# A change to a kernel

A Trainium2 kernel in raw Bass. Each change is traced through the code before it is run; then its result is given, and at the end why.

## The kernel

This version passes the check below. Parts that the changes do not touch are left out, as marked.

~~~python
import concourse.bass as bass
from concourse import mybir
from contextlib import ExitStack
def attention_layers(nc, x, ctx_nat, ctx_tr, self_mask, ctx_mask, front, dec, out):
    f32, i32 = mybir.dt.float32, mybir.dt.int32
    ALU, ACT, AX = mybir.AluOpType, mybir.ActivationFunctionType, mybir.AxisListType
    ds = bass.ds
    B, S, E = x.shape
    _, S2, C = ctx_nat.shape
    L, _, HDIM = dec["sa_q"].shape
    P = 128
    EK = E // P
    D = 64
    H = HDIM // D
    HC = HDIM // P
    FC = dec["ff_w1"].shape[2] // P
    NB = 2
    PAIRS = B // NB
    T2 = NB * S
    KJ = 3
    KR = S2 // KJ
    G = 4
    GB = H // G
    SG = NB * GB
    NH = NB * H
    V2 = HDIM // 512
    FRONT_SCALE = float(E) ** -0.5
# ... lines 28 to 34 stand in the diff
    Q_END = CA_OUT + 1 + HC // 2
    FF_OUT = Q_END + FC // 2
    SA_LAG, CA_LAG = 3, 4
# ... lines 38 to 48 stand in the diff
            self.part, self.it, self.n = part, it, {}
        def base(self, name):
            if self.part == FRONT_LOOP:
                return self.it * FRONT[name]
            if self.part == START:
                return PAIRS * FRONT[name]
            return PAIRS * FRONT[name] + BETWEEN.get(name, 0) + self.it * MAIN[name]
        def at(self, name, k):
            return self.base(name) + k
        def emptied(self, name, k):
            return self.base(name) + k + 1
        def next(self, name):
            self.n[name] = self.n.get(name, 0) + 1
            return self.n[name] - 1
        def check(self):
            want = (FRONT, BETWEEN, MAIN)[self.part]
            for name, n in self.n.items():
                assert n == want[name], (name, n, want[name])
    scope = ExitStack()
    with scope:
        def sb(name, shape, dt=f32):
            return scope.enter_context(nc.sbuf_tensor(name, shape, dt))
        def sem(name):
            return scope.enter_context(nc.semaphore(name))
# ... lines 73 to 75 left out
        masked = sb("masked", [S, 1])
        t_all = sb("t_all", [S, B, E])
        ctxT = sb("ctxT", [P, B * S2])
        ctxN = sb("ctxN", [KR, NB, KJ, C])
        w_q = sb("w_q", [P, EK, HDIM])
        w_kv = sb("w_kv", [P, EK, 2 * HDIM])
        w_o = sb("w_o", [P, HC, E])
# ... lines 83 to 85 left out
        c_o = sb("c_o", [P, HC, E])
        f_1 = sb("f_1", [P, EK, FC * P])
        f_2 = sb("f_2", [P, FC, E])
        f_b1 = sb("f_b1", [P, FC])
        norm = sb("norm", [P, 2, EK])
        pre = sb("pre", [P, 2, EK])
        o_bias = sb("o_bias", [S, 3, E])
        tw = sb("tw", [S, NB, E])
        tn = sb("tn", [S, NB, E])
        stats = sb("stats", [S, NB, 6])
# ... lines 96 to 98 left out
        tnT = sb("tnT", [P, EK, T2])
        tnT_next = sb("tnT_next", [P, EK, T2])
        k_diag = sb("k_diag", [P, HC, 2, T2])
# ... lines 102 to 104 left out
        oT = sb("oT", [P, HC, T2])
        qT = oT
        qcT = sb("qcT", [P, H, T2])
        cT = qcT
        hT = qcT[:, 0:FC, :]
        raw = sb("raw", [S, RAWS, S2])
        prob = sb("prob", [KR, PROBS, G * S])
        probT = sb("probT", [KR, 2, KJ, G * S])
        negmax = sb("negmax", [P, G * SG + NH])
        total = sb("total", [P, G * SG + NH])
        rtotal = sb("rtotal", [P, G * SG + NH])
        smask = sb("smask", [S, NB, S], i32)
        smask0 = sb("smask0", [S, NB, S], i32)
        cmask = sb("cmask", [P, NB, S2], i32)
# ... lines 119 to 132 left out
        banks = {n: scope.enter_context(nc.psum_tensor(n, [P, 512], f32))
                 for n in ("proj0", "proj1", "score0", "score1", "tr0", "tr1", "sum0", "sum1")}
        ready = {n: sem(f"{n}_ready") for n in banks}
        taken = {n: sem(f"{n}_taken") for n in banks if "score" not in n}
        setup_ids = sem("setup_ids")
        setup_done = sem("setup_done")
# ... lines 139 to 146 stand in the diff
        dve_step = sem("dve_step")
        pool_step = sem("pool_step")
        passed = sem("passed")
# ... lines 150 to 153 left out
        negmax_ready = sem("negmax_ready")
        exp_ready = sem("exp_ready")
        rtotal_ready = sem("rtotal_ready")
        prob_ready = sem("prob_ready")
# ... lines 158 to 162 left out
        def _(sp):
            def spread(a, rows):
                return a.partition_broadcast(rows)
            def load_pair_x(p):
                sp.dma_start(tw[:, :, :], x[ds(p * NB, NB)].rearrange("b s e -> s b e")).then_inc(x_loaded, 16)
                sp.dma_start(cmask[:, :, :], ctx_mask[ds(p * NB, NB)].partition_broadcast(P)).then_inc(x_loaded, 16)
# ... lines 169 to 177 stand in the diff
                sp.dma_start(w_q[:, :, :], chunks(dec["sa_q"], l)).then_inc(loaded["w_q"], 16)
                sp.dma_start(w_kv[:, :, :], chunks(dec["sa_kv"], l)).then_inc(loaded["w_kv"], 16)
            def load_w_o(l):
                sp.dma_start(w_o[:, :, :], chunks(dec["sa_ow"], l)).then_inc(loaded["w_o"], 16)
            def load_ca(l):
                sp.dma_start(c_q[:, :, :], chunks(dec["ca_q"], l)).then_inc(loaded["c_q"], 16)
                sp.dma_start(c_kT[:, :, :], chunks(dec["ca_kT"], l)).then_inc(loaded["c_kT"], 16)
                values = dec["ca_kv"][ds(l, 1), :, HDIM:2 * HDIM].rearrange("o c (h t d) -> c (o h) t d", t=2, d=D)
# ... lines 186 to 220 left out
            with sp.Fori(1, PAIRS) as p:
                sp.wait_ge(front_done, p)
                load_pair_x(p)
# ... lines 224 to 233 stand in the diff
                with sp.Fori(1, PAIRS) as p:
                    next_pair(Place(MAIN_LOOP, l * PAIRS + p - 1), p)
# ... lines 236 to 241 stand in the diff
                load_qkv(l + 1)
                at = Place(MAIN_LOOP, l * PAIRS + PAIRS - 1)
                sp.wait_ge(ready["proj1"], at.at("proj1", SA_OUT + 1))
                load_w_o(l + 1)
                next_pair(at, 0)
                load_ca(l + 1)
                sp.wait_ge(taken["proj1"], at.emptied("proj1", FF_OUT + 1))
                load_small(l + 1)
                load_ff(l + 1)
            with sp.Fori(0, L - 1) as l:
                layer(l, False)
            layer(L - 1, True)
            sp.wait_ge(taken["proj1"], Place(MAIN_LOOP, L * PAIRS).emptied("proj1", 0))
# ... lines 255 to 257 left out
        def _(pool):
# ... lines 259 to 281 left out
            with pool.Fori(0, PAIRS) as p:
                at = Place(FRONT_LOOP, p)
                pool.wait_ge(ready["proj0"], at.at("proj0", 1))
                add_bias(fbias[0:S, 0, :])
# ... lines 286 to 292 stand in the diff
                    pool.wait_ge(loaded["small"], (l + 1) * (16 * SMALL))
# ... lines 294 to 310 stand in the diff
            def fill(at, name):
                if name in taken:
                    pe.wait_ge(taken[name], at.emptied(name, at.next(name)))
# ... lines 314 to 342 stand in the diff
                at = Place(FRONT_LOOP, p)
                pe.wait_ge(x_loaded, (p + 1) * 32)
                pe.wait_ge(ctx_loaded, (p + 1) * 16)
                for n in range(3):
# ... lines 347 to 400 left out
                    else:
# ... lines 402 to 405 left out
                            for j in range(KJ):
                                ins = pe.matmul(o, probT[:, b, j, 0:S], fbias[0:KR, 2, :], start=False, stop=j == KJ - 1)
# ... lines 408 to 441 stand in the diff
                    next_layer = (it + 1) // PAIRS
                    at = Place(MAIN_LOOP, it)
                    def weights(name):
# ... lines 445 to 462 stand in the diff
                            pe.wait_ge(taken[f"tr{g % 2}"], at.emptied(f"tr{g % 2}", g // 2 + 1))
                            bank = fill(at, f"sum{g % 2}")
# ... lines 465 to 468 left out
                        if 0 <= t - SA_LAG < SG:
                            g = t - SA_LAG
                            pe.wait_ge(prob_ready, at.at("prob", g + 1))
                            bank = fill(at, f"tr{g % 2}")
                            for h in range(G):
# ... lines 474 to 488 stand in the diff
                            projected(at, f"sum{n % 2}", c_q, tnT, n)
# ... lines 490 to 496 stand in the diff
                    for t in range(NH + CA_LAG + SUM_LAG):
                        if t < NH:
# ... lines 499 to 519 left out
                        if 0 <= t - CA_LAG - SUM_LAG < NH and (t - CA_LAG - SUM_LAG) % G == G - 1:
                            g = (t - CA_LAG - SUM_LAG) // G
                            b = g // GB
                            for i in range(2):
                                pe.wait_ge(taken[f"tr{i}"], at.emptied(f"tr{i}", (SG + G * (g + 1)) // 2))
                            project(at, f"sum{g % 2}", [ctxN[:, b, j, :] for j in range(KJ)],
                                    [probT[:, g % 2, j, :] for j in range(KJ)])
# ... lines 527 to 545 stand in the diff
            def filled(at, name):
                act.wait_ge(ready[name], at.at(name, at.next(name) + 1))
                return banks[name]
# ... lines 549 to 552 left out
            def softmax_row(at, k, o, i, scale, col):
                act.wait_ge(negmax_ready, at.at("negmax", k + 1))
                act.activation(o, i, ACT.Exp, bias=negmax[0:S, col:col + 1], scale=scale,
                               accum_out=total[0:S, col:col + 1]).then_inc(exp_ready, 1)
            act.wait_ge(setup_done, 1)
            act.wait_ge(front_loaded, 16 * FRONT_DMAS)
            with act.Fori(0, PAIRS) as p:
                at = Place(FRONT_LOOP, p)
                for n in range(3):
# ... lines 562 to 568 left out
                    for b in range(NB):
                        if n != 1:
                            softmax_row(at, NB * n + b, prob[0:S, b, 0:S2], raw[:, b, :], -1.0, b)
                        else:
                            bank = banks[f"score{b}"]
                            act.wait_ge(negmax_ready, at.at("negmax", NB * n + b + 1))
                            for j in range(KJ):
                                ins = act.activation(prob[0:KR, b, j * S:(j + 1) * S], bank[0:KR, j * S:(j + 1) * S],
                                                     ACT.Exp, bias=negmax[0:KR, NB + KJ * b + j:NB + KJ * b + j + 1],
                                                     scale=FRONT_SCALE,
                                                     accum_out=total[0:KR, NB + KJ * b + j:NB + KJ * b + j + 1])
                            ins.then_inc(exp_ready, 1)
                    if n != 1:
                        bank = filled(at, "tr0")
                        copy(probT[:, 0, :, 0:S], bank[0:KR, 0:KJ * S].rearrange("p (j s) -> p j s", j=KJ))\
                            .then_inc(taken["tr0"], 1)
                    bank = filled(at, "sum0")
                    copy(fcT[:, 0:S], bank[:, 0:S]).then_inc(taken["sum0"], 1)
# ... lines 587 to 598 stand in the diff
                    ins = copy(o[h * D:(h + 1) * D, c, h, :], bank[h * D:(h + 1) * D, 0:T2])
                ins.then_inc(taken[name], 1)
# ... lines 601 to 603 left out
            def values(at):
                for b in range(NB):
                    chunk(at, v[:, b, 0:512], 512)
            def queries(at):
# ... lines 608 to 633 stand in the diff
                        if 0 <= t - SA_LAG - SUM_LAG < SG and (t - SA_LAG - SUM_LAG) % 2 == 0:
                            b, c = (t - SA_LAG - SUM_LAG) // GB, (t - SA_LAG - SUM_LAG) % GB * 2
                            bank = filled(at, "sum0")
                            for h in range(2):
                                r = slice(h * D, (h + 1) * D)
# ... lines 639 to 647 stand in the diff
                        if n >= 2:
                            chunk(at, qcT[:, 2 * n - 4:2 * n - 2, :].rearrange("p h t -> p (h t)"), 2 * T2)
                    for t in range(NH + CA_LAG + SUM_LAG):
# ... lines 651 to 657 stand in the diff
                                 bank[0:KR, 0:KJ * S].rearrange("p (j s) -> p j s", j=KJ)).then_inc(taken["tr0"], 1)
                        if t < NH:
# ... lines 660 to 668 left out
                        if KEY_STEPS.get(t, 1) % 2 == 0:
                            diagonal(at, "proj0", k_diag, KEY_STEPS[t])
                    for c in range(0, HC, 2):
# ... lines 672 to 680 stand in the diff
            def filled(at, name):
                dve.wait_ge(ready[name], at.at(name, at.next(name) + 1))
                return banks[name]
            def gate(s, value):
                dve.wait_ge(s, value)
                dve.sem_inc(passed, 1)
            def link(at, ins):
                ins.then_inc(dve_step, 1)
                gate(dve_step, at.at("dve", at.next("dve") + 1))
            def plus(o, i, bias):
                return dve.tensor_scalar(o, i, bias, None, ALU.add)
# ... lines 692 to 697 stand in the diff
                ins.then_inc(stats_ready, 1)
            def wait_rstd(at):
# ... lines 700 to 704 left out
            with dve.Fori(0, PAIRS) as p:
                at = Place(FRONT_LOOP, p)
                dve.wait_ge(x_loaded, (p + 1) * 32)
                for n in range(3):
# ... lines 709 to 713 left out
                    for b in range(NB):
                        if n != 1:
                            k = at.next(f"score{b}")
                            gate(ready[f"score{b}"], at.at(f"score{b}", k + 1))
                            dve.tensor_tensor_reduce(out=raw[:, b, :], in0=banks[f"score{b}"][0:S, 0:S2], in1=cbias[:, b, :],
                                                     scale=-FRONT_SCALE, scalar=3.4e38, op0=ALU.add, op1=ALU.min,
# ... lines 720 to 746 left out
                    dve.tensor_copy(fcT[:, S:T2], bank[:, 0:S]).then_inc(taken["sum1"], 1)
# ... lines 748 to 772 left out
            def normed(at, a):
                wait_rstd(at)
                for b in range(NB):
                    normalise(tn[:, b, :], a, b).then_inc(tn_ready, 1)
# ... lines 777 to 781 left out
            def chunk(at, o, n):
                bank = filled(at, "proj1")
# ... lines 784 to 793 stand in the diff
            for b in range(NB):
                values(at, b)
# ... lines 796 to 836 stand in the diff
                        if 0 <= t - SA_LAG - SUM_LAG < SG and (t - SA_LAG - SUM_LAG) % 2 == 1:
                            b, c = (t - SA_LAG - SUM_LAG) // GB, (t - SA_LAG - SUM_LAG) % GB * 2
                            bank = filled(at, "sum1")
                            for h in range(2):
                                r = slice(h * D, (h + 1) * D)
# ... lines 842 to 853 stand in the diff
                    for n in range(1, HC + 2, 2):
                        if n < HC:
# ... lines 856 to 858 left out
                    for t in range(NH + CA_LAG + SUM_LAG):
                        if t < NH:
                            name = f"score{t % 2}"
# ... lines 862 to 883 stand in the diff
                                            bank[0:KR, 0:KJ * S].rearrange("p (j s) -> p j s", j=KJ)).then_inc(taken["tr1"], 1)
                        if 0 <= t - CA_LAG - SUM_LAG < NH and (t - CA_LAG - SUM_LAG) % (2 * G) == 2 * G - 1:
# ... lines 886 to 888 left out
                            dve.tensor_copy(cT[:, h:h + G, b * S:(b + 1) * S],
                                            bank[:, 0:G * S].rearrange("p (h s) -> p h s", h=G)).then_inc(taken["sum1"], 1)
                        if KEY_STEPS.get(t, 0) % 2 == 1:
# ... lines 892 to 907 stand in the diff
_COLUMNS = ("bq", "bk", "bv", "ff_b1", "pre_g", "pre_b", "norm_g", "norm_b")
_FRONT = [["Wq", "bq", "Wk", "bk", "Wv", "bv", "Wo", "bo"], ["Wq", "bq", "Wk", "bk", "Wv", "bv", "gamma", "beta"],
# ... lines 910 to 938 left out
~~~

## The check

Each version is built for the chip and then run in the instruction-level simulator with its race detector on. The run must end, and the outputs must be finite and agree with the reference within bounds. A version can fail by a data race, a semaphore race, a deadlock, NaN or inf, wrong values, a read of memory that it has not written, or a refusal by the build. The simulator fills memory that was never written with NaN and refuses most reads of bytes that still belong to an earlier tile. The race detector takes semaphore waits and drains, with what follows from them, as order. Queue order serves between TensorE's matmuls and transposes, except in the row-tile case below; on another engine it does not order a compute instruction's write after an earlier compute instruction's read, whatever the distance. It also counts as data races, when nothing orders them, two engines on one PSUM bank and 32-partition quadrant, reads included; two matmuls from different row tiles of one tiling mode into one bank and quadrant; and two Pool instructions in which different Q7 cores both read or both write the same 16 partitions, the cores being counted from each operand's start partition. A wait on an engine's compute instruction covers its earlier compute instructions. Most reads of SBUF or PSUM bytes last written under another tensor's name are refused, padding included.

## Change 1, to the kernel above

~~~diff
--- before.py
+++ after.py
@@ -28,7 +28,7 @@
     SCALE = float(D) ** -0.5
     MASKED = -1.0e9 / SCALE
     FRONT = {"proj0": 14, "proj1": 14, "score0": 3, "score1": 3, "tr0": 2, "tr1": 2, "sum0": 3, "sum1": 3,
-             "stats": 1, "tn": 1, "resid": 2, "negmax": 3 * NB, "exp": 3 * NB, "prob": 3 * NB,
+             "stats": 1, "tn": 1, "resid": 2, "negmax": 3 * NB, "exp": 3 * NB, "prob": 3 * NB, "rtotal": 0,
              "dve": 4 * NB + 3, "pool": 1}
     SA_OUT = 0
     CA_OUT = 1 + V2 + 3 * HC // 2
@@ -38,11 +38,15 @@
     SUM_LAG = 2
     PROBS, RAWS = 8, 3
     KEY_STEPS = {(1 if c < HC // 2 else NH - HC // 2) + c: c for c in range(HC)}
-    MAIN = {"proj0": FF_OUT + 1, "proj1": FF_OUT + 1, "score0": (SG + NH) // 2, "score1": (SG + NH) // 2,
-            "tr0": (SG + NH) // 2, "tr1": (SG + NH) // 2, "sum0": SG + HC // 2, "sum1": SG + HC // 2,
+    EARLY = SA_LAG
+    EARLY_STEPS = (1, 4, 7)
+    SUM_Q = SG + 2
+    SUM_CA = SUM_Q + HC
+    MAIN = {"proj0": FF_OUT - 1, "proj1": FF_OUT + 1, "score0": (SG + NH) // 2, "score1": (SG + NH) // 2,
+            "tr0": (SG + NH) // 2, "tr1": (SG + NH) // 2, "sum0": SG + HC // 2 + 2, "sum1": SG + HC // 2 + 3,
             "stats": 3, "tn": 3 * NB, "resid": 3, "negmax": SG + NH, "exp": SG + NH,
-            "prob": SG + NH, "dve": 3 + 2 * SG + NH, "pool": 3}
-    BETWEEN = {"proj0": 1 + V2 + HC, "proj1": V2 + HC, "stats": 1, "tn": NB, "dve": 1, "pool": 1}
+            "prob": SG + NH, "rtotal": SG + NH, "dve": 3 + 2 * SG, "pool": 3}
+    BETWEEN = {"proj0": 1 + V2 + HC, "proj1": V2 + HC, "stats": 1, "tn": NB, "dve": 1 + 2 * EARLY, "pool": 1}
     FRONT_LOOP, START, MAIN_LOOP = range(3)
     class Place:
         def __init__(self, part, it=0):
@@ -139,8 +143,10 @@
         front_loaded = sem("front_loaded")
         x_loaded = sem("x_loaded")
         ctx_loaded = sem("ctx_loaded")
-        mask_loaded = sem("mask_loaded")
-        mask_used = sem("mask_used")
+        smask_loaded = sem("smask_loaded")
+        cmask_loaded = sem("cmask_loaded")
+        smask_used = sem("smask_used")
+        cmask_used = sem("cmask_used")
         front_done = sem("front_done")
         loaded = {n: sem(f"{n}_loaded") for n in
                   ("w_q", "w_kv", "w_o", "c_q", "c_kT", "c_v", "c_o", "f_1", "f_2", "small")}
@@ -169,9 +175,10 @@
             def load_pair_ctx(p):
                 sp.dma_start(ctxN[:, :, :, :], ctx_nat[ds(p * NB, NB)].rearrange("b (j r) c -> r b j c", r=KR))\
                     .then_inc(ctx_loaded, 16)
-            def load_pair_masks(p):
-                sp.dma_start(smask[:, :, :], self_mask[ds(p * NB, NB)].rearrange("b q k -> q b k")).then_inc(mask_loaded, 16)
-                sp.dma_start(cmask[:, :, :], ctx_mask[ds(p * NB, NB)].partition_broadcast(P)).then_inc(mask_loaded, 16)
+            def load_pair_smask(p):
+                sp.dma_start(smask[:, :, :], self_mask[ds(p * NB, NB)].rearrange("b q k -> q b k")).then_inc(smask_loaded, 16)
+            def load_pair_cmask(p):
+                sp.dma_start(cmask[:, :, :], ctx_mask[ds(p * NB, NB)].partition_broadcast(P)).then_inc(cmask_loaded, 16)
             def chunks(a, l):
                 return a[ds(l, 1)].rearrange("o (k p) n -> p (o k) n", p=P)
             def load_qkv(l):
@@ -224,10 +231,13 @@
                 load_pair_ctx(p)
             sp.wait_ge(front_done, PAIRS)
             load_pair_ctx(0)
-            load_pair_masks(0)
+            load_pair_smask(0)
+            load_pair_cmask(0)
             def next_pair(at, p):
-                sp.wait_ge(mask_used, at.it * 2 + 2)
-                load_pair_masks(p)
+                sp.wait_ge(smask_used, at.it + 1)
+                load_pair_smask(p)
+                sp.wait_ge(cmask_used, at.it + 1)
+                load_pair_cmask(p)
                 sp.wait_ge(ready["proj1"], at.at("proj1", CA_OUT + 1))
                 load_pair_ctx(p)
             def layer(l, last):
@@ -236,6 +246,8 @@
                 at = Place(MAIN_LOOP, l * PAIRS + PAIRS - 2)
                 sp.wait_ge(ready["proj1"], at.at("proj1", Q_END))
                 if last:
+                    sp.wait_ge(smask_used, L * PAIRS)
+                    load_pair_smask(0)
                     sp.sem_inc(loaded["w_q"], 16)
                     sp.sem_inc(loaded["w_kv"], 16)
                     return
@@ -286,7 +298,14 @@
                 inverse_std(at, 1)
                 pool.wait_ge(ready["proj0"], at.at("proj0", 10))
                 add_bias(fbias[0:S, 1, :])
+            def normalise_group(at, g):
+                pr = prob[0:S, g % PROBS, :].rearrange("p (h k) -> p h k", h=G)
+                pool.wait_ge(rtotal_ready, at.at("rtotal", g + 1))
+                pool.tensor_tensor(pr, pr, rtotal[0:S, G * g:G * g + G].unsqueeze(2).broadcast_to([S, G, S]), ALU.mult)\
+                    .then_inc(prob_ready, 1)
             inverse_std(Place(START), 0)
+            for g in range(EARLY - 1):
+                normalise_group(Place(MAIN_LOOP), g)
             with pool.Fori(0, L) as l:
                 with pool.Fori(0, PAIRS) as p:
                     at = Place(MAIN_LOOP, l * PAIRS + p)
@@ -294,17 +313,22 @@
                     pool.wait_ge(taken["proj1"], at.emptied("proj1", 0))
                     pool.tensor_tensor(tw[:, :, :], t_all[:, ds(p * NB, NB), :],
                                        o_bias[:, 0, :].unsqueeze(1).broadcast_to([S, NB, E]), ALU.add).then_inc(resid_ready, 1)
-                    for g in range(SG):
-                        if g == 2:
+                    for g in range(EARLY - 1, SG):
+                        if g == EARLY + 1:
                             inverse_std(at, 0)
-                        pr = prob[0:S, g % PROBS, :].rearrange("p (h k) -> p h k", h=G)
-                        pool.wait_ge(rtotal_ready, (l * PAIRS + p) * SG + g + 1)
-                        pool.tensor_tensor(pr, pr, rtotal[0:S, G * g:G * g + G].unsqueeze(2)
-                                           .broadcast_to([S, G, S]), ALU.mult).then_inc(prob_ready, 1)
+                        normalise_group(at, g)
                     for n in (1, 2):
                         inverse_std(at, 0)
                         pool.wait_ge(tn_ready, at.at("tn", NB * (n + 1)))
                         add_bias(o_bias[:, n, :])
+                        if n == 1:
+                            for i in range(NH):
+                                row = prob[0:S, i % PROBS, 0:S2]
+                                pool.wait_ge(rtotal_ready, at.at("rtotal", SG + i + 1))
+                                pool.tensor_tensor(row, row, rtotal[0:S, G * SG + i:G * SG + i + 1].broadcast_to([S, S2]),
+                                                   ALU.mult).then_inc(prob_ready, 1)
+                    for g in range(EARLY - 1):
+                        normalise_group(Place(MAIN_LOOP, l * PAIRS + p + 1), g)
                     at.check()
         @block.tensor
         def _(pe):
@@ -314,29 +338,33 @@
                 return banks[name]
             def done(ins, name):
                 ins.then_inc(ready[name], 1)
-            def transposes_of(at, a):
-                bank = fill(at, "proj0")
+            def transposes_of(at, a, name="proj0"):
+                bank = fill(at, name)
                 for k in range(EK):
                     for b in range(NB):
                         ins = pe.transpose(bank[:, k * T2 + b * S:k * T2 + (b + 1) * S], a[:, b, k * P:(k + 1) * P],
                                            ident[0:S, 0:S])
-                done(ins, "proj0")
+                done(ins, name)
             def project(at, name, weights, moving):
                 bank = fill(at, name)
                 for k, (w, m) in enumerate(zip(weights, moving)):
                     ins = pe.matmul(bank[0:w.shape[1], 0:m.shape[1]], w, m, start=k == 0, stop=k == len(weights) - 1)
                 done(ins, name)
-            def out_rows(at, stationary, weights, written=False):
+            def out_rows(at, stationary, weights, written=False, slots=("proj1",)):
                 counts = dict(at.n)
-                bank = fill(at, "proj1")
                 for b in range(NB):
+                    if b < len(slots):
+                        bank, col = fill(at, slots[b]), 0
+                    else:
+                        col = b * E
                     terms = [(a[:, b * S:(b + 1) * S], w) for a, w in zip(stationary, weights)]
                     for k, (a, w) in enumerate(terms):
                         if written and b == 0:
                             name, fills = f"proj{k % 2}", len(terms) // 2
                             pe.wait_ge(taken[name], at.emptied(name, counts[name] - fills + k // 2 + 1))
-                        ins = pe.matmul(bank[0:S, b * E:(b + 1) * E], a, w, start=k == 0, stop=k == len(terms) - 1)
-                done(ins, "proj1")
+                        ins = pe.matmul(bank[0:S, col:col + E], a, w, start=k == 0, stop=k == len(terms) - 1)
+                    if b >= NB - len(slots):
+                        done(ins, slots[b - NB + len(slots)])
             pe.wait_ge(setup_done, 1)
             pe.wait_ge(front_loaded, 16 * FRONT_DMAS)
             with pe.Fori(0, PAIRS) as p:
@@ -408,34 +436,47 @@
                         done(ins, "proj1")
                 at.check()
             pe.wait_ge(front_done, PAIRS)
-            def normed(at, n):
+            def normed(at, n, name):
                 pe.wait_ge(tn_ready, at.at("tn", NB * (n + 1)))
-                transposes_of(at, tn)
+                transposes_of(at, tn, name)
             def projected(at, name, w, m, c):
                 project(at, name, [w[:, k, c * P:(c + 1) * P] for k in range(EK)], [m[:, k, :] for k in range(EK)])
             def chunked(at, w, m, chunks):
-                for c in range(chunks):
+                for c in chunks:
                     projected(at, f"proj{c % 2}", w, m, c)
             def emptied(at, *names):
                 for name in names:
                     pe.wait_ge(taken[name], at.emptied(name, at.n[name]))
-            def values(at, layer):
-                pe.wait_ge(loaded["w_kv"], (layer + 1) * 16)
-                for b in range(NB):
-                    for n in range(V2):
-                        col = HDIM + n * 512
-                        project(at, f"proj{n % 2}", [tnT_next[:, k, b * S:(b + 1) * S] for k in range(EK)],
-                                [w_kv[:, k, col:col + 512] for k in range(EK)])
-            def queries(at, layer):
-                pe.wait_ge(loaded["w_q"], (layer + 1) * 16)
-                chunked(at, w_q, tnT_next, HC)
+            def values(at, banks_of_values):
+                for i in banks_of_values:
+                    b, n = i // V2, i % V2
+                    col = HDIM + n * 512
+                    project(at, f"proj{n % 2}", [tnT_next[:, k, b * S:(b + 1) * S] for k in range(EK)],
+                            [w_kv[:, k, col:col + 512] for k in range(EK)])
+            OUT_SLOTS = ("sum1", "proj1")
+            def self_scores(at, t):
+                b, c = t // GB, t % GB * 2
+                if t < 2:
+                    pe.wait_ge(negmax_ready, at.base("negmax"))
+                else:
+                    pe.wait_ge(exp_ready, at.at("exp", t - 1))
+                bank = banks[f"score{t % 2}"]
+                for n in range(2):
+                    ins = pe.matmul(bank[0:S, n * T2:(n + 1) * T2], qT[:, c + n, b * S:(b + 1) * S],
+                                    k_diag[:, c + n, :, b * S:(b + 1) * S], start=True, stop=True)
+                done(ins, f"score{t % 2}")
             at = Place(START)
-            normed(at, 0)
+            normed(at, 0, "proj0")
             emptied(at, "proj0")
-            values(at, 0)
-            queries(at, 0)
-            chunked(at, w_kv, tnT_next, HC)
+            pe.wait_ge(loaded["w_kv"], 16)
+            values(at, range(NB * V2))
+            pe.wait_ge(loaded["w_q"], 16)
+            chunked(at, w_q, tnT_next, range(HC))
+            chunked(at, w_kv, tnT_next, range(HC))
             at.check()
+            emptied(at, "proj0", "proj1")
+            for t in range(EARLY):
+                self_scores(Place(MAIN_LOOP), t)
             with pe.Fori(0, L) as l:
                 with pe.Fori(0, PAIRS) as p:
                     it = l * PAIRS + p
@@ -445,18 +486,9 @@
                         pe.wait_ge(loaded[name], (l + 1) * (32 if name == "c_v" else 16))
                     for n in range(2):
                         pe.wait_ge(taken[f"proj{n}"], at.emptied(f"proj{n}", 0))
-                    for t in range(SG + SA_LAG + SUM_LAG):
+                    for t in range(EARLY, SG + SA_LAG + SUM_LAG):
                         if t < SG:
-                            b, c = t // GB, t % GB * 2
-                            if t < 2:
-                                pe.wait_ge(negmax_ready, at.base("negmax"))
-                            else:
-                                pe.wait_ge(exp_ready, at.at("exp", t - 1))
-                            bank = banks[f"score{t % 2}"]
-                            for n in range(2):
-                                ins = pe.matmul(bank[0:S, n * T2:(n + 1) * T2], qT[:, c + n, b * S:(b + 1) * S],
-                                                k_diag[:, c + n, :, b * S:(b + 1) * S], start=True, stop=True)
-                            done(ins, f"score{t % 2}")
+                            self_scores(at, t)
                         if 0 <= t - SA_LAG - SUM_LAG < SG:
                             g = t - SA_LAG - SUM_LAG
                             b, c = g // GB, g % GB * 2
@@ -474,15 +506,17 @@
                                 ins = pe.transpose(bank[0:S, h * S:(h + 1) * S], prob[0:S, g % PROBS, h * S:(h + 1) * S],
                                                    ident[0:S, 0:S])
                             done(ins, f"tr{g % 2}")
-                    normed(at, 0)
                     emptied(at, "sum0", "sum1")
+                    normed(at, 0, "proj0")
                     weights("w_o")
-                    out_rows(at, [oT[:, c, :] for c in range(HC)], [w_o[:, c, :] for c in range(HC)])
+                    out_rows(at, [oT[:, c, :] for c in range(HC)], [w_o[:, c, :] for c in range(HC)], slots=OUT_SLOTS)
                     emptied(at, "proj0")
-                    values(at, next_layer)
-                    normed(at, 1)
+                    pe.wait_ge(loaded["w_kv"], (next_layer + 1) * 16)
+                    values(at, range(NB * V2 - 1))
+                    normed(at, 1, "sum0")
+                    values(at, range(NB * V2 - 1, NB * V2))
                     weights("c_q")
-                    emptied(at, "proj0")
+                    emptied(at, "sum0")
                     weights("c_kT")
                     for n in range(HC + 2):
                         if n < HC:
@@ -490,7 +524,7 @@
                         if n >= 2:
                             c = n - 2
                             slot = f"sum{c % 2}"
-                            pe.wait_ge(taken[slot], at.emptied(slot, (SG + c) // 2 + 1))
+                            pe.wait_ge(taken[slot], at.emptied(slot, (SUM_Q + c) // 2 + 1))
                             project(at, f"proj{c % 2}", [c_kT[:, c, :]], [q_diag[:, c, :, :].rearrange("p h t -> p (h t)")])
                     fills = dict(at.n)
                     pe.wait_ge(ctx_loaded, (it + PAIRS + 1) * 16)
@@ -527,19 +561,31 @@
                     weights("c_v")
                     for c in range(HC):
                         if c % 2 == 0:
-                            g = SG + HC + GB + c // 2
+                            g = SUM_CA + GB + c // 2
                             pe.wait_ge(taken[f"sum{g % 2}"], at.emptied(f"sum{g % 2}", g // 2 + 1))
                         project(at, f"proj{c % 2}", [c_v[:, 2 * c + n, :, :].rearrange("p t d -> p (t d)") for n in range(2)],
                                 [cT[:, 2 * c + n, :] for n in range(2)])
                     weights("c_o")
-                    out_rows(at, [oT[:, c, :] for c in range(HC)], [c_o[:, c, :] for c in range(HC)], written=True)
-                    queries(at, next_layer)
-                    normed(at, 2)
+                    out_rows(at, [oT[:, c, :] for c in range(HC)], [c_o[:, c, :] for c in range(HC)], written=True,
+                             slots=OUT_SLOTS)
+                    pe.wait_ge(loaded["w_q"], (next_layer + 1) * 16)
+                    chunked(at, w_q, tnT_next, range(HC - 1))
+                    normed(at, 2, "sum0")
+                    chunked(at, w_q, tnT_next, range(HC - 1, HC))
+                    fills = dict(at.n)
                     weights("f_1")
-                    emptied(at, "proj0")
-                    chunked(at, f_1, tnT, FC)
+                    emptied(at, "sum0")
+                    for c in range(FC):
+                        chunked(at, f_1, tnT, range(c, c + 1))
+                        if c in EARLY_STEPS:
+                            t = EARLY_STEPS.index(c)
+                            if t == 0:
+                                for name in ("proj0", "proj1"):
+                                    pe.wait_ge(taken[name], at.emptied(name, fills[name]))
+                            self_scores(Place(MAIN_LOOP, it + 1), t)
                     weights("f_2")
-                    out_rows(at, [hT[:, c, :] for c in range(FC)], [f_2[:, c, :] for c in range(FC)], written=True)
+                    out_rows(at, [hT[:, c, :] for c in range(FC)], [f_2[:, c, :] for c in range(FC)], written=True,
+                             slots=OUT_SLOTS)
                     at.check()
         @block.scalar
         def _(act):
@@ -587,12 +633,22 @@
                     if n != 1:
                         bank = filled(at, "proj0")
                         plus(faT[:, 0, :], bank[:, 0:T2], fcol[:, n, 2, 0:1]).then_inc(taken["proj0"], 1)
-            def normed(at, o, scale_bias):
-                bank = filled(at, "proj0")
+            def normed(at, o, scale_bias, name):
+                bank = filled(at, name)
                 for k in range(EK):
                     ins = act.activation(o[:, k, :], bank[:, k * T2:(k + 1) * T2], ACT.Identity,
                                          scale=scale_bias[:, 0, k:k + 1], bias=scale_bias[:, 1, k:k + 1])
-                ins.then_inc(taken["proj0"], 1)
+                ins.then_inc(taken[name], 1)
+            def self_exponentials(at, t):
+                act.wait_ge(ready[f"tr{t % 2}"], at.at(f"tr{t % 2}", t // 2 - PROBS // 2 + 1))
+                act.wait_ge(negmax_ready, at.at("negmax", t + 1))
+                bank = banks[f"score{t % 2}"]
+                for h in range(G):
+                    col = G * t + h
+                    ins = act.activation(prob[0:S, t % PROBS, h * S:(h + 1) * S], bank[0:S, h * S:(h + 1) * S],
+                                         ACT.Exp, bias=negmax[0:S, col:col + 1], scale=SCALE,
+                                         accum_out=total[0:S, col:col + 1])
+                ins.then_inc(exp_ready, 1)
             def diagonal(at, name, o, c):
                 bank = filled(at, name)
                 for h in range(2):
@@ -608,26 +664,20 @@
                 for c in range(0, HC, 2):
                     chunk(at, qT[:, c, :], T2)
             at = Place(START)
-            normed(at, tnT_next, norm)
+            normed(at, tnT_next, norm, "proj0")
             values(at)
             queries(at)
             for c in range(0, HC, 2):
                 diagonal(at, "proj0", k_diag, c)
             at.check()
+            for t in range(EARLY):
+                self_exponentials(Place(MAIN_LOOP), t)
             with act.Fori(0, L) as l:
                 with act.Fori(0, PAIRS) as p:
                     at = Place(MAIN_LOOP, l * PAIRS + p)
-                    for t in range(SG + SA_LAG + SUM_LAG):
+                    for t in range(EARLY, SG + SA_LAG + SUM_LAG):
                         if t < SG:
-                            act.wait_ge(ready[f"tr{t % 2}"], at.at(f"tr{t % 2}", t // 2 - PROBS // 2 + 1))
-                            act.wait_ge(negmax_ready, at.at("negmax", t + 1))
-                            bank = banks[f"score{t % 2}"]
-                            for h in range(G):
-                                col = G * t + h
-                                ins = act.activation(prob[0:S, t % PROBS, h * S:(h + 1) * S], bank[0:S, h * S:(h + 1) * S],
-                                                     ACT.Exp, bias=negmax[0:S, col:col + 1], scale=SCALE,
-                                                     accum_out=total[0:S, col:col + 1])
-                            ins.then_inc(exp_ready, 1)
+                            self_exponentials(at, t)
                         if 0 <= t - SA_LAG < SG and (t - SA_LAG) % 2 == 0:
                             bank = filled(at, "tr0")
                             copy(probT[0:S, 0, 0, :], bank[0:S, 0:G * S]).then_inc(taken["tr0"], 1)
@@ -639,9 +689,9 @@
                                 ins = copy(oT[r, c:c + 2, b * S:(b + 1) * S],
                                            bank[r, 0:2 * T2].rearrange("p (n h s) -> p n h s", n=2, h=2)[:, :, h, :])
                             ins.then_inc(taken["sum0"], 1)
-                    normed(at, tnT_next, norm)
+                    normed(at, tnT_next, norm, "proj0")
                     values(at)
-                    normed(at, tnT, norm)
+                    normed(at, tnT, norm, "sum0")
                     for n in range(0, HC + 2, 2):
                         if n < HC:
                             diagonal(at, "sum0", q_diag, n)
@@ -651,7 +701,7 @@
                         if 0 <= t - CA_LAG < NH and (t - CA_LAG) % 2 == 0:
                             i = t - CA_LAG
                             if i % G == 0:
-                                g = SG + HC + i // G
+                                g = SUM_CA + i // G
                                 act.wait_ge(ready[f"sum{g % 2}"], at.at(f"sum{g % 2}", g // 2))
                             bank = filled(at, "tr0")
                             copy(probT[:, i // G % 2, :, i % G * S:(i % G + 1) * S],
@@ -672,9 +722,14 @@
                         chunk(at, oT[:, c, :], T2)
                     queries(at)
                     act.wait_ge(loaded["small"], (l + 1) * (16 * SMALL))
-                    normed(at, tnT, pre)
+                    normed(at, tnT, pre, "sum0")
+                    early = Place(MAIN_LOOP, l * PAIRS + p + 1)
                     for c in range(0, FC, 2):
                         chunk(at, hT[:, c, :], T2, ACT.Relu, bias=f_b1[:, c:c + 1])
+                        if c == 2:
+                            self_exponentials(early, 0)
+                    for t in range(1, EARLY):
+                        self_exponentials(early, t)
                     assert at.n["proj0"] == MAIN["proj0"] and at.n["tr0"] == MAIN["tr0"] and at.n["sum0"] == MAIN["sum0"]
         @block.vector
         def _(dve):
@@ -692,6 +747,8 @@
             def statistics(at, a):
                 for b in range(NB):
                     ins = dve.bn_stats(stats[:, b, :], a[:, b, :])
+                variances(at, ins)
+            def variances(at, ins):
                 link(at, ins)
                 for b in range(NB):
                     ins = dve.bn_aggr(mv[:, b, :], stats[:, b, :])
@@ -784,10 +841,28 @@
                 dve.tensor_copy(o, bank[0:o.shape[0], 0:n]).then_inc(taken["proj1"], 1)
             def values(at, b):
                 chunk(at, v[:, b, 512:1024], 512)
+            def new_smask(it):
+                dve.wait_ge(smask_loaded, (it + 1) * 16)
+                dve.tensor_scalar(smask0[:, :, :], smask[:, :, :], 0.0, None, ALU.is_equal).then_inc(smask_used, 1)
+                gate(smask_used, it + 1)
+            def self_maxima(at, t, here):
+                name = f"score{t % 2}"
+                b, cols = t // GB, slice(G * t, G * t + G)
+                gate(ready[name], at.at(name, t // 2 + 1))
+                four = banks[name][0:S, 0:G * S].rearrange("p (h k) -> p h k", h=G)
+                link(here, dve.copy_predicated(four, smask0[:, b, :].unsqueeze(1).broadcast_to([S, G, S]),
+                                             masked[:, 0:1].unsqueeze(1).broadcast_to([S, G, S])))
+                link(here, dve.reduce_max(rtotal[0:S, cols], four, AX.X))
+                dve.tensor_scalar(negmax[0:S, cols], rtotal[0:S, cols], -SCALE, None, ALU.mult).then_inc(negmax_ready, 1)
+            def self_reciprocals(at, t):
+                cols = slice(G * t, G * t + G)
+                dve.wait_ge(exp_ready, at.at("exp", t + 1))
+                dve.reciprocal(rtotal[0:S, cols], total[0:S, cols]).then_inc(rtotal_ready, 1)
             def queries(at, chunks):
                 for c in chunks:
                     chunk(at, qT[:, c, :], T2)
             at = Place(START)
+            new_smask(0)
             first = t_all[:, 0:NB, :]
             statistics(at, first)
             normed(at, first)
@@ -796,41 +871,35 @@
             queries(at, range(1, HC, 2))
             for c in range(1, HC, 2):
                 diagonal(at, "proj1", k_diag, c)
+            for t in range(EARLY):
+                self_maxima(Place(MAIN_LOOP), t, at)
+                if t > 0:
+                    self_reciprocals(Place(MAIN_LOOP), t - 1)
             at.check()
             with dve.Fori(0, L) as l:
                 with dve.Fori(0, PAIRS) as p:
                     it = l * PAIRS + p
                     at = Place(MAIN_LOOP, it)
                     next_tokens = t_all[:, ds((p + 1) % PAIRS * NB, NB), :]
-                    def residual(o):
+                    def residual(o, with_statistics=True):
                         dve.wait_ge(resid_ready, at.at("resid", at.next("resid") + 1))
-                        bank = filled(at, "proj1")
-                        dve.tensor_tensor(o, bank[0:S, 0:NB * E].rearrange("p (b e) -> p b e", b=NB), tw[:, :, :],
-                                          ALU.add).then_inc(taken["proj1"], 1)
-                    def new_statistics():
-                        dve.wait_ge(taken["proj1"], at.emptied("proj1", at.n["proj1"]))
-                        statistics(at, tw)
-                    dve.wait_ge(mask_loaded, (it + 1) * 32)
-                    dve.tensor_scalar(smask0[:, :, :], smask[:, :, :], 0.0, None, ALU.is_equal).then_inc(mask_used, 1)
+                        for b, name in enumerate(("sum1", "proj1")):
+                            bank = filled(at, name)
+                            dve.tensor_tensor(o[:, b, :], bank[0:S, 0:E], tw[:, b, :], ALU.add).then_inc(taken[name], 1)
+                            if with_statistics:
+                                dve.wait_ge(taken[name], at.emptied(name, at.n[name]))
+                                ins = dve.bn_stats(stats[:, b, :], o[:, b, :])
+                        if with_statistics:
+                            variances(at, ins)
+                    dve.wait_ge(cmask_loaded, (it + 1) * 16)
                     dve.tensor_scalar(cbias[:, :, :], cmask[0:S, :, :], 0.0, MASKED, ALU.is_equal, ALU.mult)\
-                        .then_inc(mask_used, 1)
-                    gate(mask_used, it * 2 + 2)
-                    for t in range(SG + SA_LAG + SUM_LAG):
+                        .then_inc(cmask_used, 1)
+                    gate(cmask_used, it + 1)
+                    for t in range(EARLY, SG + SA_LAG + SUM_LAG):
                         if t < SG:
-                            name = f"score{t % 2}"
-                            b, cols = t // GB, slice(G * t, G * t + G)
-                            k = at.next(name)
-                            gate(ready[name], at.at(name, k + 1))
-                            four = banks[name][0:S, 0:G * S].rearrange("p (h k) -> p h k", h=G)
-                            link(at, dve.copy_predicated(four, smask0[:, b, :].unsqueeze(1).broadcast_to([S, G, S]),
-                                                         masked[:, 0:1].unsqueeze(1).broadcast_to([S, G, S])))
-                            link(at, dve.reduce_max(rtotal[0:S, cols], four, AX.X))
-                            dve.tensor_scalar(negmax[0:S, cols], rtotal[0:S, cols], -SCALE, None, ALU.mult)\
-                                .then_inc(negmax_ready, 1)
-                        if 0 <= t - 1 < SG:
-                            cols = slice(G * (t - 1), G * t)
-                            dve.wait_ge(exp_ready, at.at("exp", t))
-                            dve.reciprocal(rtotal[0:S, cols], total[0:S, cols]).then_inc(rtotal_ready, 1)
+                            self_maxima(at, t, at)
+                        if t - 1 < SG:
+                            self_reciprocals(at, t - 1)
                         if 0 <= t - SA_LAG < SG and (t - SA_LAG) % 2 == 1:
                             bank = filled(at, "tr1")
                             dve.tensor_copy(probT[0:S, 1, 0, :], bank[0:S, 0:G * S]).then_inc(taken["tr1"], 1)
@@ -842,12 +911,11 @@
                                 ins = dve.tensor_copy(oT[r, c:c + 2, b * S:(b + 1) * S],
                                                       bank[r, 0:2 * T2].rearrange("p (n h s) -> p n h s", n=2, h=2)[:, :, h, :])
                             ins.then_inc(taken["sum1"], 1)
-                        if t == 2:
+                        if t == EARLY + 1:
                             statistics(at, next_tokens)
-                        if t == 4:
+                        if t == EARLY + 3:
                             normed(at, next_tokens)
-                    residual(tw[:, :, :])
-                    new_statistics()
+                    residual(tw)
                     values(at, 0)
                     normed(at, tw)
                     values(at, 1)
@@ -862,22 +930,19 @@
                             col = G * SG + t
                             if t >= RAWS:
                                 gate(exp_ready, at.at("exp", SG + t - RAWS + 1))
-                            gate(ready[name], at.at(name, at.next(name) + 1))
+                            gate(ready[name], at.at(name, (SG + t) // 2 + 1))
                             dve.tensor_tensor_reduce(out=raw[:, t % RAWS, :], in0=banks[name][0:S, 0:S2],
                                                      in1=cbias[:, t // H, :], scale=-SCALE, scalar=3.4e38,
                                                      op0=ALU.add, op1=ALU.min, accum_out=negmax[0:S, col:col + 1])\
                                 .then_inc(negmax_ready, 1)
                         if 0 <= t - 1 < NH:
-                            k = SG + t - 1
                             col = G * SG + t - 1
-                            row = prob[0:S, (t - 1) % PROBS, 0:S2]
-                            dve.wait_ge(exp_ready, at.at("exp", k + 1))
-                            link(at, dve.reciprocal(rtotal[0:S, col:col + 1], total[0:S, col:col + 1]))
-                            dve.tensor_scalar(row, row, rtotal[0:S, col:col + 1], None, ALU.mult).then_inc(prob_ready, 1)
+                            dve.wait_ge(exp_ready, at.at("exp", SG + t))
+                            dve.reciprocal(rtotal[0:S, col:col + 1], total[0:S, col:col + 1]).then_inc(rtotal_ready, 1)
                         if 0 <= t - CA_LAG < NH and (t - CA_LAG) % 2 == 1:
                             i = t - CA_LAG
                             if i % G == 1:
-                                g = SG + HC + i // G
+                                g = SUM_CA + i // G
                                 dve.wait_ge(ready[f"sum{g % 2}"], at.at(f"sum{g % 2}", g // 2))
                             bank = filled(at, "tr1")
                             dve.tensor_copy(probT[:, i // G % 2, :, i % G * S:(i % G + 1) * S],
@@ -892,16 +957,23 @@
                             diagonal(at, "proj1", k_diag, KEY_STEPS[t])
                     for c in range(1, HC, 2):
                         chunk(at, oT[:, c, :], T2)
-                    residual(tw[:, :, :])
-                    new_statistics()
+                    residual(tw)
                     queries(at, (1,))
                     normed(at, tw)
                     queries(at, range(3, HC, 2))
+                    early = Place(MAIN_LOOP, it + 1)
                     for c in range(1, FC, 2):
                         bank = filled(at, "proj1")
                         dve.tensor_scalar(hT[:, c, :], bank[:, 0:T2], f_b1[:, c:c + 1], 0.0, ALU.add, ALU.max)\
                             .then_inc(taken["proj1"], 1)
-                    residual(t_all[:, ds(p * NB, NB), :])
+                        if c == 3:
+                            new_smask(it + 1)
+                            self_maxima(early, 0, at)
+                            self_maxima(early, 1, at)
+                    self_reciprocals(early, 0)
+                    self_maxima(early, 2, at)
+                    self_reciprocals(early, 1)
+                    residual(t_all[:, ds(p * NB, NB), :], with_statistics=False)
                     assert all(at.n[k] == MAIN[k] for k in ("proj1", "tr1", "sum1", "dve", "stats", "resid"))
 _DECODER = ["sa_kv", "sa_q", "sa_ow", "sa_ob", "ca_kv", "ca_q", "ca_ow", "ca_ob", "ff_w1", "ff_b1", "ff_w2", "ff_b2",
             "pre_g", "pre_b", "norm_g", "norm_b"]
~~~

### Trace

1. Hunks in order.
- FRONT gains rtotal 0.
- EARLY=3, EARLY_STEPS, SUM_Q, SUM_CA; new MAIN and BETWEEN counts.
- The mask semaphores split in two; SP loads smask and cmask separately, with an extra smask load in the last layer.
- Pool: normalise_group, groups 0 and 1 hoisted, cross rows moved from the Vector engine.
- PE: out_rows over sum1 and proj1, later norm transposes on sum0, values split, three score groups hoisted into the feed-forward part.
- ACT: normed on a named bank, self_exponentials hoisted.
- DVE: new_smask, self_maxima, self_reciprocals hoisted, residual per batch, link dropped in the cross part.

2. Sizes. `v[:, b, 512:1024]` gives HDIM=1024, so V2=2, H=16, HC=8, GB=4, SG=8, NH=32. CA_OUT=15 and Q_END=20. FC is not printed; hT fits in qcT, so FC ≤ 16, and index 7 must occur.

3. Do the counts hold?
- proj0: 1 norm + 2 values + 4 c_kT + 4 keys + 4 c_v + 4 queries + FC/2 = 19+FC/2 = FF_OUT-1.
- proj1: 3 outs + 2+4+4+4+4 + FC/2 = 21+FC/2 = FF_OUT+1.
- sum0: 4 self + 1 + 4 c_q + 4 cross + 1 = 14. sum1: 4+4+4+3 = 15.
- dve: 3 statistics + 16 links = 19. BETWEEN: 1+6 = 7.
All equal the constants. CA_OUT still names proj1 fill 15, so the SP waits keep their meaning.

4. SUM_Q and SUM_CA. Before c_q, sum0 has 4+1=5 fills and sum1 has 4+1=5; SUM_Q//2=5. `(SUM_Q + c) // 2 + 1` at c=0 asks for six drains of sum0, which includes c_q's first; c=7 asks nine of sum1. The cross part starts at nine in both, and 18//2=9. The probT wait for group 2 is `ready sum0 >= base+10`, the fill of group 0. Correct.

5. out_rows. b=0 fills sum1 and b=1 fills proj1, each with its own done. With written=True, counts is copied before either fill, and the drains of all chunks are awaited during b=0. In self attention `emptied(at, "sum0", "sum1")` precedes it, so oT is complete. DVE drains sum1, then proj1, the same order.

6. Does bn_stats read tw too early? `dve.wait_ge(taken[name], at.emptied(name, at.n[name]))` waits for that very drain. The same wait covers the older bn_aggr that read stats. variances links the second bn_stats before bn_aggr. Closed.

7. smask. START's new_smask makes smask_used 1; trip it makes it it+2. SP for trip it waits it+1, then loads; the new value is awaited as (it+2)*16. Loads total 1+(L-1)*PAIRS+(PAIRS-1)+1 = L*PAIRS+1, exactly what the last trip asks. The extra load waits smask_used ≥ L*PAIRS, reached in trip L*PAIRS-2. SP's earlier waits in a trip (CA_OUT, Q_END) precede the feed-forward part, so no cycle. `gate(smask_used, it + 1)` in new_smask(0) and later orders smask0 before its reader, and linked copy_predicated instructions order the old reads before the rewrite.

8. Hoisted scores: what do they overwrite? t=0 and 1 wait `negmax_ready` at the next base, all 32 cross maxima, so the score banks are free. t=2 waits exp at(1), the reader of score0. qT is written by queries; at c=1 both proj banks are awaited to fills taken after queries. k_diag drains are older on the same banks. Writes of queries into qT=oT follow proj fills issued after out_rows. Closed.

9. Prob slots early. ACT waits `at.at(tr, t // 2 - PROBS // 2 + 1)`: for t=0 it is base-3, thus 17 of 20 fills of the earlier trip. Slot 0's last row is i=24, fill 4+12+1=17. Slot 2 is i=26, fill 18, and t=2 asks 18. Exact.

10. Deadlock in the feed-forward part, with FC=8. PE: c0, c1, s0, c2, c3, c4, s1, c5, c6, c7, s2. ACT drains c0, c2, then exp0, which needs maxima 0. DVE drains c1, c3, then maxima 0 and 1; s1 needs only c4, whose fill needs ACT's c2 drain. c6 needs ACT's c4 drain after exp0; c7 needs DVE's c5 drain. s2 needs exp0. Then DVE reciprocal 0, maxima 2, reciprocal 1 (exp1 by ACT after its loop), residual. A larger FC only appends chunks. It advances.

11. rtotal order. Early reciprocals 0 and 1, then 2 at t=3 of the next trip: indices follow. Is a column rewritten while Pool reads it? The Pool multiply increments prob_ready, PE transposes after it, and DVE has since waited on later PE fills. The reciprocal over the maximum waits exp_ready, behind negmax_ready, so the negmax read is over. total and negmax follow the same chain.

12. Cross rows on Pool. `pool.wait_ge(rtotal_ready, ... SG + i + 1)` follows DVE's reciprocal, which waited exp_ready for the row; row and rtotal are thus visible. Operands are SBUF, all from partition 0, so each Q7 core keeps its own partitions. The removed link ordered only rtotal to the row multiply, now replaced by rtotal_ready. Pool increments per trip: 8+32=40=MAIN prob. Pool's add_bias for n=1 precedes the rows, so DVE's second residual gets its signal. The PE wait before cross transposes is left out; its numbering is unchanged.

13. Pool's inverse_std moves before group 4, DVE's statistics to t=4, normed to t=6. Groups 2 and 3 need reciprocals at t=3 and t=4, before statistics. No circle.

14. Split values. PE issues 0,1,2, the transposes, then 3. DVE drains value bank 1, normalises, drains 3. tn is rewritten only after DVE has waited for out_rows, behind the former transposes. For queries, tn_ready comes after DVE's c=1 drain; chunk 5 awaits c=3's drain, after normed, which depends on Pool only. tnT is rewritten after c_q's reads; f_1 waits `emptied(at, "sum0")`.

15. START: PE awaits both proj banks before s0; Pool normalises after its inverse_std. Shared prob_ready increments by DVE in front and Pool later are separated by rtotal_ready, which follows PE's front waits.

16. No fault was found. The riskiest new access is the early exponential into prob slots 0 to 2, closed by the tr wait of step 9. The remaining doubt lies in left-out cross-attention waits. The forecast is a pass.

Verdict before the run: it passes the check (chance of passing: 84 in 100).

### Result

The version passed the check.

## Why change 1 passed

A near version failed with a data race:

~~~text
PsumBankConflict: PSUM bank conflict (core 0): DVE READ(proj1) and the earlier PE WRITE(proj1) both use PSUM bank 1, partitions 0-31, and nothing orders them: the earlier instruction is PE instruction #552 and engine DVE is only synchronized with PE instructions through #544.
Prior Instruction I-1143 :  PE Matmult out=[dt.float32@proj1_set+256:[[512, 112], [1, 256]]] in=[dt.float32@w_o_set+1792:[[2048, 128], [1, 256]], dt.float32@oT_set+1680:[[1792, 128], [1, 112]]] start_tensor_calc=False stop_tensor_calc=True tile_size=(128, 128) tile_position=(0, 0)  update:S[proj1_ready]++1
[cut]
~~~

From that version to this one (the hunks that bear on the fault; 12 others are left out):

~~~diff
--- before.py
+++ after.py
@@ -351,8 +351,11 @@
                     ins = pe.matmul(bank[0:w.shape[1], 0:m.shape[1]], w, m, start=k == 0, stop=k == len(weights) - 1)
                 done(ins, name)
-            def out_rows(at, stationary, weights, written=False, fills_each=1):
+            def out_rows(at, stationary, weights, written=False, slots=("proj1",)):
                 counts = dict(at.n)
-                bank = fill(at, "proj1")
                 for b in range(NB):
+                    if b < len(slots):
+                        bank, col = fill(at, slots[b]), 0
+                    else:
+                        col = b * E
                     terms = [(a[:, b * S:(b + 1) * S], w) for a, w in zip(stationary, weights)]
                     for k, (a, w) in enumerate(terms):
@@ -360,8 +363,7 @@
                             name, fills = f"proj{k % 2}", len(terms) // 2
                             pe.wait_ge(taken[name], at.emptied(name, counts[name] - fills + k // 2 + 1))
-                        ins = pe.matmul(bank[0:S, b * E:(b + 1) * E], a, w, start=k == 0, stop=k == len(terms) - 1)
-                    if fills_each == NB or b == NB - 1:
-                        done(ins, "proj1")
-                at.n["proj1"] += fills_each - 1
+                        ins = pe.matmul(bank[0:S, col:col + E], a, w, start=k == 0, stop=k == len(terms) - 1)
+                    if b >= NB - len(slots):
+                        done(ins, slots[b - NB + len(slots)])
             pe.wait_ge(setup_done, 1)
             pe.wait_ge(front_loaded, 16 * FRONT_DMAS)
@@ -452,4 +454,5 @@
                     project(at, f"proj{n % 2}", [tnT_next[:, k, b * S:(b + 1) * S] for k in range(EK)],
                             [w_kv[:, k, col:col + 512] for k in range(EK)])
+            OUT_SLOTS = ("sum1", "proj1")
             def self_scores(at, t):
                 b, c = t // GB, t % GB * 2
@@ -505,8 +508,8 @@
                             done(ins, f"tr{g % 2}")
                     emptied(at, "sum0", "sum1")
-                    normed(at, 0, "sum1")
+                    normed(at, 0, "proj0")
                     weights("w_o")
-                    out_rows(at, [oT[:, c, :] for c in range(HC)], [w_o[:, c, :] for c in range(HC)], fills_each=NB)
-                    emptied(at, "sum1")
+                    out_rows(at, [oT[:, c, :] for c in range(HC)], [w_o[:, c, :] for c in range(HC)], slots=OUT_SLOTS)
+                    emptied(at, "proj0")
                     pe.wait_ge(loaded["w_kv"], (next_layer + 1) * 16)
                     values(at, range(NB * V2 - 1))
@@ -565,5 +568,5 @@
                     weights("c_o")
                     out_rows(at, [oT[:, c, :] for c in range(HC)], [c_o[:, c, :] for c in range(HC)], written=True,
-                             fills_each=NB)
+                             slots=OUT_SLOTS)
                     pe.wait_ge(loaded["w_q"], (next_layer + 1) * 16)
                     chunked(at, w_q, tnT_next, range(HC - 1))
@@ -583,5 +586,5 @@
                     weights("f_2")
                     out_rows(at, [hT[:, c, :] for c in range(FC)], [f_2[:, c, :] for c in range(FC)], written=True,
-                             fills_each=NB)
+                             slots=OUT_SLOTS)
                     at.check()
         @block.scalar
@@ -886,10 +884,9 @@
                     def residual(o, with_statistics=True):
                         dve.wait_ge(resid_ready, at.at("resid", at.next("resid") + 1))
-                        for b in range(NB):
-                            bank = filled(at, "proj1")
-                            dve.tensor_tensor(o[:, b, :], bank[0:S, b * E:(b + 1) * E], tw[:, b, :], ALU.add)\
-                                .then_inc(taken["proj1"], 1)
+                        for b, name in enumerate(("sum1", "proj1")):
+                            bank = filled(at, name)
+                            dve.tensor_tensor(o[:, b, :], bank[0:S, 0:E], tw[:, b, :], ALU.add).then_inc(taken[name], 1)
                             if with_statistics:
-                                dve.wait_ge(taken["proj1"], at.emptied("proj1", at.n["proj1"]))
+                                dve.wait_ge(taken[name], at.emptied(name, at.n[name]))
                                 ins = dve.bn_stats(stats[:, b, :], o[:, b, :])
                         if with_statistics:
~~~

The easiest place to break is the residual that now starts on batch 0 while TensorE still computes batch 1. In the passing version `out_rows` gets `slots=OUT_SLOTS`, so b=0 fills `sum1` and b=1 fills `proj1`. `if b >= NB - len(slots)` gives each bank its own `done`, and `residual` calls `filled(at, name)` for `("sum1", "proj1")` in turn. The batch 0 read therefore touches a bank that the batch 1 matmuls do not write.

The near version also signalled after each batch (`fills_each=NB`), but both halves lay in `proj1` at `b * E:(b + 1) * E`. Its message fits. The write is at `proj1_set+256`, with `w_o_set+1792` (7·256) and `oT_set+1680` (7·224+112), which is the last term of b=1. Vector is synchronized only through #544, eight matmuls before #552, where b=0 likely ended; its read is likely the batch 0 addition.

Disjoint columns do not help. The check counts two engines on one bank and 32-partition quadrant as a race, and the Trainium skill's PSUM page says the hardware raises `PSUM_COLLISION` there. The kernel before the change was protected by a single `done(ins, "proj1")` after both batches.

The rest rests on the counts: `sum1` gains three fills a trip, matched in MAIN, `SUM_Q` and `SUM_CA`.

The trace in hindsight. The forecast was right. Step 5 decided it: separate banks, separate `done`, and draining in the same order. It did not state the bank rule, though, and step 16 named the prob slots as the riskiest access instead of the batch 0 read beside the batch 1 matmuls. The fill counts recompute: `sum0` 14, `sum1` 15, `dve` 19, 40 increments of `prob_ready`, and 17 and 18 `tr0` fills for slots 0 and 2. Steps 12 and 16 left the cross-attention waits on prob open because those lines are left out; the pass settles them for the checker. Step 10 assumed FC=8, which is not printed, and argued that larger values only append chunks.

To carry over. When a change signals a PSUM result in parts so that another engine can start early, check that the parts still being written lie in another bank (or another 32-partition quadrant), since disjoint columns of one bank still conflict; then recount the fills of every bank that received a part.
